# Two layers of graph attention with routed two-expert feed-forward blocks

A Trainium2 kernel in Tile, and a series of changes to it. Each change is traced through the code, then its result is given.

The kernel takes `x` in blocks of 512 rows; on the check's inputs N is 8192, so `NB` is 16 and two layers give 32 block passes. Each pass is a generator `attend` of twelve steps (layer norm, projection, masked softmax within groups of 64, ELU) and a generator `route` of ten steps, which picks two experts per row and scatters the rows into per-expert lists in DRAM. `Slots` then works through units of 256 list rows: `fetch`, `x`, `h` and `y` load, transpose, and apply the expert's two matmuls, and results are scattered to `res` in layer 0 or added into `out` in layer 1. SP, PE, DVE and ScalarE issue in code order under `manual_schedule`, so the opening chains and the main loop interleave the steps by hand. Tile supplies the semaphores, and the pools' slot counts limit how many tiles of one tag are live.

## The inputs

The reference program's inputs, by name, type and shape:

~~~text
x: float32 [128, 64, 256]
adj: int32 [128, 64, 64]
L0_gnn_W: float32 [256, 256]
L0_gnn_a: float32 [512, 1]
L0_ffn_router_w: float32 [8, 256]
L0_ffn_w1: float32 [8, 256, 256]
L0_ffn_b1: float32 [8, 256]
L0_ffn_w2: float32 [8, 256, 256]
L0_ffn_b2: float32 [8, 256]
L1_gnn_W: float32 [256, 256]
L1_gnn_a: float32 [512, 1]
L1_ffn_Wg: float32 [256, 8]
L1_ffn_bg: float32 [8]
L1_ffn_bias: float32 [8]
L1_ffn_W1: float32 [8, 256, 512]
L1_ffn_b1: float32 [8, 512]
L1_ffn_W2: float32 [8, 512, 256]
L1_ffn_b2: float32 [8, 256]
~~~

## The kernel

This version passes the check below.

~~~python
from contextlib import ExitStack
import concourse.bass as bass
import concourse.tile as tile
from concourse import mybir
from concourse.masks import make_identity, make_upper_triangular
from concourse._compat import with_exitstack
F32 = mybir.dt.float32
I32 = mybir.dt.int32
AF = mybir.ActivationFunctionType
ALU = mybir.AluOpType
AX = mybir.AxisListType
SP = mybir.EngineType.SP
ORDERED = {SP, mybir.EngineType.PE, mybir.EngineType.DVE, mybir.EngineType.Activation}
P = 128
NG = 64
D = 256
KD = D // P
E = 8
TT = 4
TB = TT * P
NEG_BIG = 9000000000000000.0
LN_EPS = 1e-5
ALPHA = 0.2
SL = 256
ST = SL // P
ROW = [D + 2, D + 4]
META = D
@with_exitstack
def adj_ffn_kernel(
    ctx: ExitStack,
    tc: tile.TileContext,
    x: bass.AP,
    adj: bass.AP,
    gnn_w: list,
    gnn_a: list,
    router: list,
    w1: list,
    b1: list,
    w2: list,
    b2: list,
    bg: bass.AP,
    gbias: bass.AP,
    out: bass.AP,
):
    nc = tc.nc
    N = x.shape[0]
    NT = N // P
    NB = N // TB
    CUT = NB // 2 + 1
    CAP = N + 2 * SL
    SB = 2 * TB // SL
    FIRST = 3
    LAG = 2
    SF = SB * LAG + E - 1
    KS = (2 * LAG + 2) * SB // 2
    HC = [w.shape[2] // P for w in w1]
    O2 = [KD * h * P for h in HC]
    OB2 = [o + h * D for o, h in zip(O2, HC)]
    OB1 = [o + D for o in OB2]
    WC = [o + h for o, h in zip(OB1, HC)]
    const = ctx.enter_context(tc.tile_pool(name="const", bufs=1))
    work = ctx.enter_context(tc.tile_pool(name="work", bufs=3))
    small = ctx.enter_context(tc.tile_pool(name="small", bufs=2))
    slot = ctx.enter_context(tc.tile_pool(name="slot", bufs=2))
    ps_c = ctx.enter_context(tc.tile_pool(name="ps_c", bufs=2, space=bass.MemoryType.PSUM))
    ps_s = ctx.enter_context(tc.tile_pool(name="ps_s", bufs=1, space=bass.MemoryType.PSUM))
    x_t = x.rearrange("(b t p) d -> b p t d", t=TT, p=P)
    adj_t = adj.rearrange("(b t p) j -> b p t j", t=TT, p=P)
    out_t = out.rearrange("(b t p) d -> b p t d", t=TT, p=P)
    def dram(name, shape):
        return nc.dram_tensor(name, shape, F32, kind="Internal").ap()
    lists = [dram(f"lists{l}", (E * CAP + E * SL, ROW[l])) for l in range(2)]
    bcat = [dram(f"bcat{l}", (E, P, D + HC[l])) for l in range(2)]
    mid = dram("mid", (N, D))
    res = [dram(f"res{i}", (2 * N, D)) for i in range(2)]
    mid_t = mid.rearrange("(b t p) d -> b p t d", t=TT, p=P)
    res_t = [r.rearrange("(b t p k) d -> b p t (k d)", t=TT, p=P, k=2) for r in res]
    sums_t = [mid_t, out_t]
    def part(b):
        return int(b >= CUT)
    ctx.enter_context(tc.manual_schedule(engines=ORDERED))
    ident = const.tile([P, P], F32, name="ident")
    make_identity(nc, ident)
    imod = const.tile([P, NG], F32, name="imod")
    nc.gpsimd.tensor_tensor(imod, ident[:, 0:NG], ident[:, NG : 2 * NG], ALU.add)
    same = const.tile([P, P], F32, name="same")
    nc.gpsimd.memset(same, 0.0)
    for g in range(2):
        r = slice(g * NG, (g + 1) * NG)
        nc.gpsimd.memset(same[r, r], 1.0)
    nhalf = const.tile([P, TT], F32, name="nhalf")
    nc.gpsimd.memset(nhalf, -0.5)
    before = const.tile([P, P], F32, name="before")
    make_upper_triangular(nc, before, 1.0, diag=False)
    ones = const.tile([P, P], F32, name="ones")
    nc.gpsimd.memset(ones, 1.0)
    order = const.tile([P, E], F32, name="order")
    eidx = const.tile([P, E + 1], F32, name="eidx")
    start = const.tile([P, E], F32, name="start")
    upto = const.tile([P, E, E], F32, name="upto")
    nc.gpsimd.memset(upto, 0.0)
    for e in range(E):
        nc.gpsimd.memset(order[:, e : e + 1], float(E - e))
        nc.gpsimd.memset(eidx[:, e : e + 1], float(e))
        nc.gpsimd.memset(start[:, e : e + 1], float(e * CAP))
        nc.gpsimd.memset(upto[:, e, 0 : e + 1], 1.0)
    nc.gpsimd.memset(eidx[:, E : E + 1], float(E))
    pad = const.tile([P, ST, ROW[1]], F32, name="pad")
    nc.gpsimd.memset(pad, 0.0)
    nc.gpsimd.memset(pad[:, :, META : META + 1], float(2 * N))
    nc.gpsimd.memset(pad[:, :, META + 1 : META + 2], -1.0)
    pT_bd = [const.tile([P, TT, P], F32, name=f"pT_bd{i}") for i in range(3)]
    for t in pT_bd:
        nc.gpsimd.memset(t, 0.0)
    gw, av = [], []
    def load_gw(l):
        gw.append(const.tile([P, KD, D + 2], F32, name=f"gw{l}"))
        av.append(const.tile([P, KD, 2], F32, name=f"av{l}"))
        nc.sync.dma_start(
            out=gw[l][:, :, 0:D], in_=gnn_w[l].rearrange("(k p) f -> p k f", p=P)
        )
        nc.sync.dma_start(out=av[l], in_=gnn_a[l])
    def make_gw(l):
        wt = work.tile([P, KD, D], F32, tag="xt", name=f"wt{l}", bufs=2)
        for o in range(KD):
            pt = ps_c.tile([P, D], F32, tag="a", name=f"pwt{l}_{o}")
            for k in range(KD):
                nc.tensor.transpose(
                    pt[:, k * P : (k + 1) * P], gw[l][:, k, o * P : (o + 1) * P], ident
                )
            nc.scalar.copy(wt[:, o, :], pt)
        for k in range(KD):
            pa = ps_c.tile([P, 2], F32, tag="a", name=f"pa{l}_{k}")
            for o in range(KD):
                nc.tensor.matmul(
                    pa,
                    lhsT=wt[:, o, k * P : (k + 1) * P],
                    rhs=av[l][:, o, :],
                    start=(o == 0),
                    stop=(o == KD - 1),
                )
            nc.scalar.copy(gw[l][:, k, D : D + 2], pa)
    rw = [const.tile([P, KD, E], F32, name=f"rw{l}") for l in range(2)]
    gb2 = const.tile([P, 2, E], F32, name="gb2")
    def load_router():
        for l in range(2):
            nc.sync.dma_start(out=rw[l], in_=router[l].rearrange("(k p) e -> p k e", p=P))
        nc.sync.dma_start(out=gb2[:, 0, :], in_=bg.partition_broadcast(P))
        nc.sync.dma_start(out=gb2[:, 1, :], in_=gbias.partition_broadcast(P))
    def counted(name, shape, pattern, base, mult):
        ti = work.tile(shape, I32, tag="cap", name=f"{name}_i")
        nc.gpsimd.iota(ti, pattern=pattern, base=base, channel_multiplier=mult)
        t = const.tile(shape, F32, name=name)
        nc.vector.tensor_copy(t, ti)
        return t
    def gather_biases(l):
        tb = work.tile([P, E, D + HC[l]], F32, tag="yb", name=f"tb{l}", bufs=2)
        nc.sync.dma_start(
            out=tb[:, :, 0:D],
            in_=b2[l].rearrange("e d -> (e d)").partition_broadcast(P).rearrange(
                "p (e d) -> p e d", e=E
            ),
        )
        nc.sync.dma_start(out=tb[:, :, D : D + HC[l]], in_=b1[l])
        if l == 0:
            nc.vector.tensor_scalar(tb[:, :, 0:D], tb[:, :, 0:D], -2.0, None, ALU.add)
        return tb
    def put_biases(l, tb):
        nc.sync.dma_start(out=bcat[l].rearrange("e p d -> p e d"), in_=tb)
    def ln_stats(xb, name):
        st = small.tile([P, TT, 6], F32, tag="st", name=f"st_{name}")
        mv = small.tile([P, TT, 2], F32, tag="mv", name=f"mv_{name}", bufs=4)
        for t in range(TT):
            nc.vector.bn_stats(st[:, t, :], xb[:, t, :])
            nc.vector.bn_aggr(mv[:, t, :], st[:, t, :])
        ve = small.tile([P, TT], F32, tag="ve", name=f"ve_{name}")
        nc.vector.tensor_scalar(ve, mv[:, :, 1], LN_EPS, None, ALU.add)
        rs = small.tile([P, TT], F32, tag="rs", name=f"rs_{name}", bufs=4)
        nc.gpsimd.tensor_tensor(rs, ve, nhalf, ALU.pow)
        return mv, rs
    def ln_apply(xb, stats, outs, name):
        mv, rs = stats
        nb = small.tile([P, TT], F32, tag="nb", name=f"nb_{name}", bufs=4)
        nc.vector.scalar_tensor_tensor(nb, mv[:, :, 0], -1.0, rs, ALU.mult, ALU.mult)
        for t in range(TT):
            nc.scalar.activation(
                outs(t), xb[:, t, :], AF.Identity, bias=nb[:, t : t + 1], scale=rs[:, t : t + 1]
            )
        return nb
    def transposed(src, tag, ptag, name, both):
        xt = work.tile([P, KD, TB], F32, tag=tag, name=f"xt_{name}", bufs=2)
        for k in range(KD):
            pt = ps_c.tile([P, TB], F32, tag=ptag, name=f"pt_{name}_{k}")
            for t in range(TT):
                nc.tensor.transpose(
                    pt[:, t * P : (t + 1) * P], src[:, t, k * P : (k + 1) * P], ident
                )
            if k % 2 == 0 and not both:
                nc.vector.tensor_copy(xt[:, k, :], pt)
            else:
                nc.scalar.copy(xt[:, k, :], pt)
        return xt
    def attend(l, b, blk):
        name = f"g{l}_{b}"
        xs, yb, ai = blk["in"]
        if l > 0:
            for t in range(TT):
                for k in range(2):
                    nc.vector.scalar_tensor_tensor(
                        xs[:, t, :],
                        yb[:, t, k * D : (k + 1) * D],
                        cs[:, b * TT + t, k : k + 1],
                        xs[:, t, :],
                        ALU.mult,
                        ALU.add,
                    )
        yield
        stats = ln_stats(xs, name)
        m = work.tile([P, TT, NG], F32, tag="cap", name=f"cap_{name}")
        nc.gpsimd.tensor_scalar(m, ai, 0.0, -NEG_BIG, ALU.is_le, ALU.mult)
        yield
        xn = work.tile([P, TT, D], F32, tag="xn", name=f"xn_{name}", bufs=2)
        ln_apply(xs, stats, lambda t: xn[:, t, :], name)
        yield
        xt = transposed(xn, "xt", "a", name, l == 0 and b < FIRST)
        yield
        wh = work.tile([P, TT, D + 2], F32, tag="wh", name=f"wh_{name}")
        for t in range(TT):
            pw = ps_c.tile([P, D + 2], F32, tag="a", name=f"pw_{name}_{t}")
            for k in range(KD):
                nc.tensor.matmul(
                    pw,
                    lhsT=xt[:, k, t * P : (t + 1) * P],
                    rhs=gw[l][:, k, :],
                    start=(k == 0),
                    stop=(k == KD - 1),
                )
            nc.scalar.copy(wh[:, t, :], pw)
        yield
        sm2 = work.tile([P, TT, NG], F32, tag="sm2", name=f"sm2_{name}")
        nc.vector.tensor_tensor(
            sm2,
            imod.unsqueeze(1).to_broadcast([P, TT, NG]),
            wh[:, :, D + 1 : D + 2].to_broadcast([P, TT, NG]),
            ALU.mult,
        )
        yield
        pe = ps_c.tile([P, TT, NG], F32, tag="a", name=f"pe_{name}")
        nc.tensor.matmul(pe, lhsT=same, rhs=sm2, start=True, stop=False)
        nc.tensor.matmul(
            pe,
            lhsT=ident,
            rhs=wh[:, :, D : D + 1].to_broadcast([P, TT, NG]),
            start=False,
            stop=True,
        )
        ee = work.tile([P, TT, NG], F32, tag="ee", name=f"ee_{name}")
        if l == 1:
            nc.scalar.copy(ee, pe)
            nc.vector.scalar_tensor_tensor(ee, ee, ALPHA, ee, ALU.mult, ALU.max)
            nc.vector.tensor_tensor(ee, ee, m, ALU.add)
        else:
            nc.vector.tensor_tensor(ee, pe, m, ALU.add)
        mx = small.tile([P, TT], F32, tag="emx", name=f"emx_{name}")
        nc.vector.tensor_reduce(mx, ee, AX.X, ALU.max, negate=True)
        sm = small.tile([P, TT], F32, tag="esm", name=f"esm_{name}")
        for t in range(TT):
            nc.scalar.activation(
                ee[:, t, :], ee[:, t, :], AF.Exp, bias=mx[:, t : t + 1],
                accum_out=sm[:, t : t + 1],
            )
        yield
        rc = small.tile([P, TT], F32, tag="erc", name=f"erc_{name}")
        nc.vector.reciprocal(rc, sm)
        nc.vector.tensor_tensor(ee, ee, rc.unsqueeze(2).to_broadcast([P, TT, NG]), ALU.mult)
        yield
        pp = ps_c.tile([NG, TT, P], F32, tag="a", name=f"pp_{name}")
        for t in range(TT):
            nc.tensor.transpose(pp[:, t, :], ee[:, t, :], ident)
        pT = pT_bd[(NB * l + b) % 3]
        nc.vector.tensor_copy(pT[0:NG, :, 0:NG], pp[:, :, 0:NG])
        nc.scalar.copy(pT[NG:P, :, NG:P], pp[:, :, NG:P])
        yield
        po, ex = [], []
        for h in range(TT // 2):
            po.append(ps_c.tile([P, 2, D], F32, tag="a", name=f"po_{name}_{h}"))
            for j in range(2):
                nc.tensor.matmul(
                    po[h][:, j, :],
                    lhsT=pT[:, 2 * h + j, :],
                    rhs=wh[:, 2 * h + j, 0:D],
                    start=True,
                    stop=True,
                )
            ex.append(work.tile([P, 2, D], F32, tag="ex", name=f"ex_{name}_{h}"))
            nc.scalar.activation(ex[h], po[h], AF.Exp)
        yield
        xb = work.tile([P, TT, D], F32, tag="xb", name=f"xb_{name}")
        blk["xb"] = xb
        rs = [slice(2 * h, 2 * h + 2) for h in range(TT // 2)]
        for h, r in enumerate(rs):
            nc.vector.scalar_tensor_tensor(xb[:, r, :], po[h], 0.0, xs[:, r, :], ALU.max, ALU.add)
        yield
        for h, r in enumerate(rs):
            nc.vector.scalar_tensor_tensor(
                xb[:, r, :], ex[h], 1.0, xb[:, r, :], ALU.min, ALU.add
            )
    def largest(lg, name):
        mx = small.tile([P, TT], F32, tag="mx", name=f"mx_{name}", bufs=4)
        nc.vector.tensor_reduce(mx, lg, AX.X, ALU.max)
        eq = small.tile([P, TT, E], F32, tag="eq", name=f"eq_{name}")
        nc.vector.tensor_tensor(
            eq, lg, mx.unsqueeze(2).to_broadcast([P, TT, E]), ALU.is_equal
        )
        nc.vector.tensor_tensor(
            eq, eq, order.unsqueeze(1).to_broadcast([P, TT, E]), ALU.mult
        )
        mo = small.tile([P, TT], F32, tag="mo", name=f"mo_{name}", bufs=4)
        nc.vector.tensor_reduce(mo, eq, AX.X, ALU.max)
        oh = small.tile([P, TT, E], F32, tag="oh", name=f"oh_{name}", bufs=4)
        nc.vector.tensor_tensor(
            oh, eq, mo.unsqueeze(2).to_broadcast([P, TT, E]), ALU.is_equal
        )
        return mx, mo, oh
    cs = const.tile([P, NT, 2], F32, name="cs")
    base = [start, start]
    done = [None, None]
    written = [[], []]
    filled = [[], []]
    summed = []
    def unordered(group, ins, keep=()):
        tc.declare_no_dep(
            ins.ins, group=group, keep=[i.ins for i in keep], reason="different rows"
        )
        tc.add_to_no_dep_group(group, ins.ins)
    def route(l, b, blk):
        name = f"r{l}_{b}"
        xb = blk["xb"]
        stats = ln_stats(xb, name)
        yield
        tn = work.tile([P, TT, ROW[1]], F32, tag="tn", name=f"tn_{name}")
        nb = ln_apply(xb, stats, lambda t: tn[:, t, 0:D], name)
        if l == 0:
            rs1 = small.tile([P, TT], F32, tag="rs1", name=f"rs1_{name}")
            nc.vector.tensor_scalar(rs1, stats[1], 1.0, None, ALU.add)
        yield
        tT = transposed(tn, "tT", "r", name, l == 0 and b < FIRST)
        yield
        pl = ps_c.tile([P, TT, E], F32, tag="r", name=f"pl_{name}")
        for t in range(TT):
            for k in range(KD):
                nc.tensor.matmul(
                    pl[:, t, :],
                    lhsT=tT[:, k, t * P : (t + 1) * P],
                    rhs=rw[l][:, k, :],
                    start=(k == 0),
                    stop=(k == KD - 1),
                )
        lg = small.tile([P, TT, E], F32, tag="lg", name=f"lg_{name}")
        if l == 0:
            nc.vector.tensor_copy(lg, pl)
        else:
            nc.vector.tensor_tensor(lg, pl, gb2[:, 0:1, :].to_broadcast([P, TT, E]), ALU.add)
            nc.vector.tensor_tensor(lg, lg, gb2[:, 1:2, :].to_broadcast([P, TT, E]), ALU.add)
        m1, o1, oh1 = largest(lg, f"{name}a")
        if l == 0:
            for t in range(TT):
                nc.scalar.activation(
                    xb[:, t, :], xb[:, t, :], AF.Identity, bias=nb[:, t : t + 1],
                    scale=rs1[:, t : t + 1],
                )
        ins = nc.gpsimd.dma_start(out=sums_t[l][b], in_=xb)
        if l == 1:
            unordered("sums", ins)
            summed.append(ins)
        yield
        l2 = small.tile([P, TT, E], F32, tag="l2", name=f"l2_{name}")
        nc.vector.scalar_tensor_tensor(l2, oh1, -1e30, lg, ALU.mult, ALU.add)
        m2, o2, oh2 = largest(l2, f"{name}b")
        mm = small.tile([P, TT, E], F32, tag="mm", name=f"mm_{name}")
        nc.vector.tensor_tensor(mm, oh1, oh2, ALU.add)
        q = small.tile([P, TT], F32, tag="q", name=f"q_{name}")
        nc.vector.tensor_tensor(q, m2, m1, ALU.subtract)
        yield
        nc.scalar.activation(q, q, AF.Exp)
        yield
        r = slice(b * TT, (b + 1) * TT)
        c1 = small.tile([P, TT], F32, tag="c1", name=f"c1_{name}")
        nc.vector.tensor_scalar(c1, q, 1.0, None, ALU.add)
        nc.vector.tensor_scalar(
            tn[:, :, META + 1 : META + 2], o1.unsqueeze(2), -1.0, float(E), ALU.mult, ALU.add
        )
        if l == 0:
            nc.vector.tensor_copy(tn[:, :, META : META + 1], token2[:, r].unsqueeze(2))
            w1st, w2nd, less = cs[:, r, 0:1], cs[:, r, 1:2], 0.0
        else:
            nc.vector.tensor_copy(tn[:, :, META : META + 1], token[:, r].unsqueeze(2))
            w1st, w2nd, less = tn[:, :, META + 2 : META + 3], tn[:, :, META + 3 : META + 4], 1.0
        nc.vector.reciprocal(w1st, c1.unsqueeze(2))
        nc.vector.scalar_tensor_tensor(
            w2nd, q.unsqueeze(2), less, w1st, ALU.subtract, ALU.mult
        )
        yield
        pn = ps_c.tile([P, 2, TT * E], F32, tag="r", name=f"pn_{name}")
        mf = mm.rearrange("p t e -> p (t e)")
        nc.tensor.matmul(pn[:, 0, :], lhsT=before, rhs=mf, start=True, stop=True)
        nc.tensor.matmul(pn[:, 1, :], lhsT=ones, rhs=mf, start=True, stop=True)
        at = small.tile([P, TT + 1, E], F32, tag="at", name=f"at_{name}", bufs=3)
        nc.vector.tensor_copy(at[:, 0, :], base[l])
        for t in range(TT):
            nc.vector.tensor_tensor(
                at[:, t + 1, :], at[:, t, :], pn[:, 1, t * E : (t + 1) * E], ALU.add
            )
        base[l] = at[:, TT, :]
        ps = small.tile([P, TT, E], F32, tag="ps", name=f"ps_{name}")
        nc.vector.tensor_tensor(
            ps, pn[:, 0, :].rearrange("p (t e) -> p t e", e=E), at[:, 0:TT, :], ALU.add
        )
        pos = small.tile([P, 2, TT], F32, tag="pos", name=f"pos_{name}")
        for k, oh in enumerate((oh1, oh2)):
            nc.vector.tensor_tensor(oh, oh, ps, ALU.mult)
            nc.vector.tensor_reduce(pos[:, k, :], oh, AX.X, ALU.add)
        ix = small.tile([P, 2, TT], I32, tag="ix", name=f"ix_{name}")
        nc.vector.tensor_copy(ix, pos)
        yield
        wr = []
        for t in range(TT):
            for k in range(2):
                ins = nc.gpsimd.indirect_dma_start(
                    out=lists[l],
                    out_offset=bass.IndirectOffsetOnAxis(ap=ix[:, k, t : t + 1], axis=0),
                    in_=tn[:, t, 0 : ROW[l]],
                    in_offset=None,
                )
                unordered(f"lists{l}", ins, keep=filled[l])
                wr.append(ins)
        written[l].append(wr)
        yield
        if b - (CUT if b >= CUT and l == 0 else 0) >= LAG:
            slots.take(l, b, SB, plan(l, f"p{l}_{b}", SB, False))
        if b == NB - 1 or (l == 0 and b == CUT - 1):
            fill_up(l, b)
            slots.take(l, b, SF, plan(l, f"p{l}_{b}r", SF, True), True)
    def fill_up(l, b):
        bi = small.tile([P, E], I32, tag="bi", name=f"bi{l}_{b}")
        nc.vector.tensor_copy(bi, base[l])
        wr = []
        for e in range(E):
            r = nc.values_load(
                bi[0:1, e : e + 1], engines=[SP], min_val=0, max_val=E * CAP - SL,
                skip_runtime_bounds_check_because="a list ends within its room",
            )
            ins = nc.sync.dma_start(
                out=lists[l][bass.ds(r, SL), :].rearrange("(t p) d -> p t d", p=P),
                in_=pad[:, :, 0 : ROW[l]],
            )
            unordered(f"lists{l}", ins)
            wr.append(ins)
        written[l].append(wr)
        filled[l].extend(wr)
    def plan(l, name, n, last):
        if done[l] is None:
            du = small.tile([P, E + 1], F32, tag="du", name=f"du_{name}", bufs=3)
            nc.vector.tensor_scalar(du, eidx, float(CAP // SL), None, ALU.mult)
            done[l] = du
        lf = small.tile([P, E], F32, tag="lf", name=f"lf_{name}")
        nc.vector.scalar_tensor_tensor(lf, done[l][:, 0:E], -float(SL), base[l], ALU.mult, ALU.add)
        gt = small.tile([P, E, KS], F32, tag="gt", name=f"gt_{name}")
        if not last:
            nc.vector.tensor_scalar(lf, lf, float(SL - 1), None, ALU.subtract)
        nc.vector.tensor_tensor(
            gt,
            lf.unsqueeze(2).to_broadcast([P, E, KS]),
            steps.unsqueeze(1).to_broadcast([P, E, KS]),
            ALU.is_gt,
        )
        ns = small.tile([P, E], F32, tag="ns", name=f"ns_{name}")
        nc.vector.tensor_reduce(ns, gt, AX.X, ALU.add)
        cu = small.tile([P, E, E], F32, tag="cu", name=f"cu_{name}")
        nc.vector.tensor_tensor(cu, upto, ns.unsqueeze(1).to_broadcast([P, E, E]), ALU.mult)
        cum = small.tile([P, E], F32, tag="cum", name=f"cum_{name}")
        nc.vector.tensor_reduce(cum, cu, AX.X, ALU.add)
        ge = small.tile([P, SF, E + 1], F32, tag="ge", name=f"ge_{name}")
        nc.vector.tensor_tensor(
            ge[:, 0:n, 0:E],
            cum.unsqueeze(1).to_broadcast([P, n, E]),
            snum[:, 0:n].unsqueeze(2).to_broadcast([P, n, E]),
            ALU.is_le,
        )
        es = small.tile([P, SF], F32, tag="es", name=f"es_{name}", bufs=5)
        nc.vector.tensor_reduce(es[:, 0:n], ge[:, 0:n, 0:E], AX.X, ALU.add)
        pv = small.tile([P, E + 1], F32, tag="pv", name=f"pv_{name}")
        nc.vector.tensor_tensor(pv[:, 0:E], cum, ns, ALU.subtract)
        nc.vector.tensor_scalar(pv[:, E : E + 1], eidx[:, 0:1], float(SB * LAG), None, ALU.add)
        w = small.tile([P, E + 1], F32, tag="w", name=f"w_{name}")
        nc.vector.tensor_tensor(w, done[l], pv, ALU.subtract)
        nc.vector.tensor_tensor(
            ge[:, 0:n, :],
            eidx.unsqueeze(1).to_broadcast([P, n, E + 1]),
            es[:, 0:n].unsqueeze(2).to_broadcast([P, n, E + 1]),
            ALU.is_equal,
        )
        nc.vector.tensor_tensor(
            ge[:, 0:n, :], ge[:, 0:n, :], w.unsqueeze(1).to_broadcast([P, n, E + 1]), ALU.mult
        )
        us = small.tile([P, SF], F32, tag="us", name=f"us_{name}")
        nc.vector.tensor_reduce(us[:, 0:n], ge[:, 0:n, :], AX.X, ALU.add)
        tab = small.tile([P, 2, SF], I32, tag="tab", name=f"tab_{name}", bufs=5)
        nc.vector.tensor_tensor(tab[:, 0, 0:n], us[:, 0:n], snum[:, 0:n], ALU.add)
        nc.vector.tensor_scalar(tab[:, 1, 0:n], es[:, 0:n], float(E - 1), None, ALU.min)
        if last:
            tk = ns
        else:
            tk = small.tile([P, E], F32, tag="tk", name=f"tk_{name}")
            nc.vector.tensor_scalar(tk, pv[:, 0:E], -1.0, float(n), ALU.mult, ALU.add)
            nc.vector.scalar_tensor_tensor(tk, tk, 0.0, ns, ALU.max, ALU.min)
        du = small.tile([P, E + 1], F32, tag="du", name=f"du2_{name}", bufs=3)
        nc.vector.tensor_copy(du[:, E : E + 1], done[l][:, E : E + 1])
        nc.vector.tensor_tensor(du[:, 0:E], done[l][:, 0:E], tk, ALU.add)
        done[l] = du
        if last:
            at = small.tile([P, E], F32, tag="bu", name=f"bu_{name}")
            nc.vector.tensor_scalar(at, du[:, 0:E], float(SL), None, ALU.mult)
            base[l] = at
        return es, tab, sum(written[l], [])
    def fetch(l, name, s, tab, filled):
        u = nc.values_load(
            tab[0:1, 0, s : s + 1], engines=[SP], min_val=0, max_val=(E * CAP + E * SL) // SL - 1,
            skip_runtime_bounds_check_because="the plan's units are within the lists",
        )
        xg = slot.tile([P, ST, ROW[1]], F32, tag="xg", name=f"xg_{name}", bufs=8)
        ins = nc.sync.dma_start(
            out=xg[:, :, 0 : ROW[l]],
            in_=lists[l][bass.ds(u * SL, SL), :].rearrange("(t p) d -> p t d", p=P),
        )
        unordered(f"lists{l}", ins, keep=filled)
        return xg
    class Slots:
        def __init__(self):
            self.all = []
            self.nf = self.nw = self.nx = self.nh = self.ny = 0
            self.limit = 0
            self.ready = None
            self.last = []
        def take(self, l, b, n, plan, rest=False):
            es, tab, ins = plan
            for s in range(n):
                self.all.append(
                    {"l": l, "s": s, "es": es, "tab": tab, "filled": ins,
                     "part": part(b), "sums": list(summed), "rest": rest}
                )
        def fetch(self):
            self.limit = self.nf
            while self.nf < min(len(self.all), self.ny + 8):
                sl = self.all[self.nf]
                sl["xg"] = fetch(sl["l"], f"s{self.nf}", sl["s"], sl["tab"], sl["filled"])
                self.nf += 1
        def weights(self):
            k = self.nw
            self.nw += 1
            sl = self.all[k]
            l = sl["l"]
            e = nc.values_load(
                sl["tab"][0:1, 1, sl["s"] : sl["s"] + 1], engines=[SP], min_val=0, max_val=E - 1,
                skip_runtime_bounds_check_because="the plan's experts are below E",
            )
            wc = slot.tile([P, WC[l]], F32, tag="wc", name=f"wc_s{k}", bufs=4)
            nc.sync.dma_start(
                out=wc[:, 0 : O2[l]].rearrange("p (k f) -> p k f", k=KD),
                in_=w1[l][bass.ds(e, 1), :, :].rearrange("o (k p) f -> p (o k) f", p=P),
            )
            nc.sync.dma_start(
                out=wc[:, O2[l] : OB2[l]].rearrange("p (k f) -> p k f", k=HC[l]),
                in_=w2[l][bass.ds(e, 1), :, :].rearrange("o (k p) f -> p (o k) f", p=P),
            )
            nc.sync.dma_start(
                out=wc[:, OB2[l] : WC[l]],
                in_=bcat[l][bass.ds(e, 1), :, :].rearrange("o p f -> (o p) f"),
            )
            sl["wc"] = wc
        def ahead(self):
            while self.nw < min(self.ny + 4, len(self.all)):
                self.weights()
        def x(self):
            k = self.nx
            if k == min(self.limit, self.nf) or k > self.nh:
                return
            self.nx += 1
            sl = self.all[k]
            self.ahead()
            xg = sl["xg"]
            px = ps_s.tile([P, KD, SL], F32, tag="px", name=f"px_s{k}")
            for c in range(KD):
                for t in range(ST):
                    nc.tensor.transpose(
                        px[:, c, t * P : (t + 1) * P], xg[:, t, c * P : (c + 1) * P], ident
                    )
            xT = slot.tile([P, KD, SL], F32, tag="xT", name=f"xT_s{k}")
            nc.vector.tensor_copy(xT, px)
            to = slot.tile([P, ST], I32, tag="to", name=f"to_s{k}", bufs=8)
            other = xg[:, :, META + 1], sl["es"][:, sl["s"] : sl["s"] + 1]
            if sl["l"] == 0:
                nc.vector.scalar_tensor_tensor(
                    to, *other, xg[:, :, META], ALU.not_equal, ALU.add
                )
            else:
                if sl["rest"]:
                    free = slot.tile([P, ST], F32, tag="free", name=f"free_s{k}")
                    nc.vector.tensor_tensor(free, xg[:, :, META], place, ALU.subtract)
                    le = slot.tile([P, ST, SL], F32, tag="le", name=f"le_s{k}", bufs=1)
                    for t in range(ST):
                        nc.vector.tensor_scalar(
                            le[:, t, :], places, free[:, t : t + 1], None, ALU.is_ge
                        )
                    sl["le"] = le
                else:
                    nc.vector.tensor_copy(to, xg[:, :, META])
                cf = slot.tile([P, ST], F32, tag="cf", name=f"cf_s{k}", bufs=6)
                nc.vector.scalar_tensor_tensor(
                    cf, *other, xg[:, :, META + 3], ALU.not_equal, ALU.mult
                )
                nc.vector.tensor_tensor(cf, cf, xg[:, :, META + 2], ALU.add)
                sl["cf"] = cf
            sl["xT"], sl["to"] = xT, to
        def spare(self, k):
            sl = self.all[k]
            at = sl["xg"][:, :, META]
            le = sl["le"]
            pu = ps_c.tile([P, ST], F32, tag="r", name=f"pu_s{k}")
            for u in range(ST):
                for t in range(ST):
                    nc.tensor.matmul(
                        pu[:, u : u + 1],
                        lhsT=le[:, t, u * P : (u + 1) * P],
                        rhs=ones[:, 0:1],
                        start=(t == 0),
                        stop=(t == ST - 1),
                    )
            ix = slot.tile([P, ST], F32, tag="ix", name=f"ix_s{k}")
            nc.vector.scalar_tensor_tensor(ix, place, -2.0 * N, pu, ALU.add, ALU.add)
            nc.vector.scalar_tensor_tensor(ix, at, 2.0 * N, ix, ALU.is_equal, ALU.mult)
            nc.vector.tensor_tensor(sl["to"], ix, at, ALU.add)
        def h(self):
            k = self.nh
            self.weighted()
            if k == self.nx or k == self.ny + 2:
                return
            self.nh += 1
            sl = self.all[k]
            l = sl["l"]
            wc, xT = sl["wc"], sl["xT"]
            hT = slot.tile([P, HC[l], SL], F32, tag="hT", name=f"hT_s{k}")
            for f in range(0, HC[l], 2):
                ph = ps_s.tile([P, 2, SL], F32, tag="ph", name=f"ph_s{k}_{f}", bufs=2)
                for j in range(2):
                    for c in range(KD):
                        o = c * HC[l] * P + (f + j) * P
                        nc.tensor.matmul(
                            ph[:, j, :],
                            lhsT=wc[:, o : o + P],
                            rhs=xT[:, c, :],
                            start=(c == 0),
                            stop=(c == KD - 1),
                        )
                for j in range(2):
                    nc.scalar.activation(
                        hT[:, f + j, :], ph[:, j, :], AF.Gelu if l == 0 else AF.Relu,
                        bias=wc[:, OB1[l] + f + j : OB1[l] + f + j + 1],
                    )
            sl["hT"] = hT
            if l == 1 and sl["rest"]:
                self.spare(k)
        def y(self):
            k = self.ny
            self.weighted()
            if k == self.nh:
                return
            self.ny += 1
            sl = self.all[k]
            l = sl["l"]
            wc, hT = sl["wc"], sl["hT"]
            py = ps_s.tile([P, ST, D], F32, tag="py", name=f"py_s{k}")
            for t in range(ST):
                for f in range(HC[l]):
                    nc.tensor.matmul(
                        py[:, t, :],
                        lhsT=hT[:, f, t * P : (t + 1) * P],
                        rhs=wc[:, O2[l] + f * D : O2[l] + (f + 1) * D],
                        start=(f == 0),
                        stop=(f == HC[l] - 1),
                    )
            ys = slot.tile([P, ST, D], F32, tag="ys", name=f"ys_s{k}", bufs=4)
            nc.vector.tensor_tensor(
                ys, py, wc[:, OB2[l] : OB1[l]].unsqueeze(1).to_broadcast([P, ST, D]), ALU.add
            )
            sl["ys"] = ys
            for t in range(ST):
                if l == 0:
                    ins = nc.gpsimd.indirect_dma_start(
                        out=res[sl["part"]],
                        out_offset=self.row(sl, t),
                        in_=ys[:, t, :],
                        in_offset=None,
                        bounds_check=2 * N - 1,
                        oob_is_err=False,
                    )
                    unordered(f"res{sl['part']}", ins)
            if l == 1:
                self.ready = k
            self.ahead()
        def row(self, sl, t):
            return bass.IndirectOffsetOnAxis(ap=sl["to"][:, t : t + 1], axis=0)
        def weighted(self):
            k = self.ready
            if k is None:
                return
            self.ready = None
            sl = self.all[k]
            ys, cf = sl["ys"], sl["cf"]
            now = []
            for t in range(ST):
                nc.scalar.activation(
                    ys[:, t, :], ys[:, t, :], AF.Identity, scale=cf[:, t : t + 1]
                )
                ins = nc.gpsimd.indirect_dma_start(
                    out=out,
                    out_offset=self.row(sl, t),
                    in_=ys[:, t, :],
                    in_offset=None,
                    compute_op=ALU.add,
                )
                unordered("sums", ins, keep=self.last + sl["sums"])
                now.append(ins)
            self.last = now
    def load_block(l, b, first=None):
        xs = work.tile([P, TT, D], F32, tag="xs", name=f"xs{l}_{b}")
        yb = None
        nc.sync.dma_start(out=xs, in_=(mid_t if l else x_t)[b])
        if first:
            first()
        if l:
            yb = work.tile([P, TT, 2 * D], F32, tag="yb", name=f"yb{l}_{b}", bufs=2)
            nc.sync.dma_start(out=yb, in_=res_t[part(b)][b])
        ai = work.tile([P, TT, NG], I32, tag="adj", name=f"adj{l}_{b}")
        nc.sync.dma_start(out=ai, in_=adj_t[b])
        return xs, yb, ai
    def rest_of_lists(l):
        for e in range(E):
            r = E * CAP + e * SL
            nc.sync.dma_start(
                out=lists[l][r : r + SL, :].rearrange("(t p) d -> p t d", p=P),
                in_=pad[:, :, 0 : ROW[l]],
            )
    slots = Slots()
    blks = [{"l": l, "b": b} for l in range(2) for b in range(NB)]
    def there(i):
        return 0 <= i < len(blks) and blks[i]
    def load(i, first=None):
        if there(i):
            k = blks[i]
            if k["l"]:
                assert all(s["l"] or s["part"] != part(k["b"]) for s in slots.all[slots.ny :])
            k["in"] = load_block(k["l"], k["b"], first)
            k["a"] = attend(k["l"], k["b"], k)
    def a(i, n=1):
        if there(i):
            for _ in range(n):
                next(blks[i]["a"], None)
    def r(i, n=1):
        if there(i):
            k = blks[i]
            if "r" not in k:
                k["r"] = route(k["l"], k["b"], k)
            for _ in range(n):
                next(k["r"], None)
    h, y, x = slots.h, slots.y, slots.x
    load(0, lambda: load_gw(0))
    load(1)
    load(2)
    load_router()
    a(0, 2)
    make_gw(0)
    a(0)
    a(1, 2)
    token2 = counted("token2", [P, NT], [[2 * P, NT]], 0, 2)
    token = counted("token", [P, NT], [[P, NT]], 0, 1)
    place = counted("place", [P, ST], [[P, ST]], 0, 1)
    att = lambda b: [(a, b)] * 9 + [(a, b, 2), (a, b)]
    chains = [
        (0, att(0)[3:] + [(r, 0)] * 10),
        (1, att(1)[2:] + [(r, 1)] * 10),
        (2, att(2) + [(r, 2)] * 10),
        (11, att(FIRST) + [(r, FIRST)] * 2),
        (20, [(a, FIRST + 1)] * 3),
    ]
    turn = 0
    while any(c for _, c in chains):
        for first, chain in chains:
            if turn >= first and chain:
                stage, *what = chain.pop(0)
                stage(*what)
        if turn == 2:
            places = counted("places", [P, SL], [[1, SL]], 0, 0)
            steps = counted("steps", [P, KS], [[SL, KS]], 0, 0)
            snum = counted("snum", [P, SF], [[1, SF]], 0, 0)
            tb0 = gather_biases(0)
        if turn == 5:
            put_biases(0, tb0)
            load_gw(1)
        if turn in (6, 8, 11):
            load(FIRST + (turn - 6) // 2)
        if turn == 11:
            make_gw(1)
        turn += 1
    slots.fetch()
    for t in range(FIRST, len(blks)):
        n = t + 1
        more = slots.nf - slots.ny > SB or len(slots.all) - slots.ny > SB
        if t + 3 != NB:
            load(t + 3)
        if t == FIRST:
            put_biases(1, gather_biases(1))
            rest_of_lists(0)
        if t == FIRST + 1:
            rest_of_lists(1)
        a(n)
        h()
        x()
        a(n)
        r(t - 1)
        a(n)
        h()
        r(t)
        slots.fetch()
        if more:
            x()
        a(n)
        r(t)
        if t + 2 != NB:
            a(t + 2)
        y()
        a(n)
        (h if more else x)()
        r(t)
        a(n)
        y()
        a(t + 2, 1 + (t + 2 == NB))
        if more:
            x()
        a(n)
        r(t)
        h()
        a(n)
        if more:
            y()
        x()
        a(n)
        h()
        r(n)
        y()
        a(t + 2)
        r(t)
        r(t)
        y()
        slots.fetch()
        x()
        r(n)
        r(t)
        if t + 3 == NB:
            load(t + 3)
    r(len(blks) - 1)
    slots.fetch()
    h()
    x()
    while slots.ny < len(slots.all):
        h()
        x()
        y()
        slots.fetch()
    slots.weighted()
def kernel(**inputs):
    import numpy as _np
    import concourse.bacc as _bacc
    from concourse.bass_utils import run_bass_kernel_spmd as _run
    a = {n: _np.ascontiguousarray(v) for n, v in inputs.items()}
    def laid(v):
        return _np.ascontiguousarray(v)
    def scores(v):
        return laid(v.reshape(2, KD, P).transpose(2, 1, 0))
    def hidden(v):
        return laid(v.reshape(E, -1, P).transpose(2, 0, 1))
    nc = _bacc.Bacc("TRN2", target_bir_lowering=False, num_devices=1)
    arrays = {}
    def given(name, v):
        arrays[f"in_{name}_dram"] = v
        return nc.dram_tensor(
            f"in_{name}_dram", v.shape, mybir.dt.from_np(v.dtype), kind="ExternalInput"
        ).ap()
    n, g, d = a["x"].shape
    args = [
        given("x", a["x"].reshape(n * g, d)),
        given("adj", a["adj"].reshape(n * g, g)),
        [given(f"gnn_w{l}", a[f"L{l}_gnn_W"]) for l in range(2)],
        [given(f"gnn_a{l}", scores(a[f"L{l}_gnn_a"])) for l in range(2)],
        [given("router0", laid(a["L0_ffn_router_w"].T)), given("router1", a["L1_ffn_Wg"])],
        [given("w1_0", a["L0_ffn_w1"]), given("w1_1", a["L1_ffn_W1"])],
        [given("b1_0", hidden(a["L0_ffn_b1"])), given("b1_1", hidden(a["L1_ffn_b1"]))],
        [given("w2_0", a["L0_ffn_w2"]), given("w2_1", a["L1_ffn_W2"])],
        [given("b2_0", a["L0_ffn_b2"]), given("b2_1", a["L1_ffn_b2"])],
        given("bg", a["L1_ffn_bg"]),
        given("bias", a["L1_ffn_bias"]),
    ]
    out = nc.dram_tensor("out_dram", (n * g, d), F32, kind="ExternalOutput").ap()
    with tile.TileContext(nc) as tc:
        adj_ffn_kernel(tc, *args, out)
    r = _run(nc, [arrays], core_ids=[0])
    return r.results[0]["out_dram"].reshape(n, g, d)
~~~

## The check

Each version is built for the chip and then run in the instruction-level simulator with its race detector on. The run must end, and the outputs must be finite and agree with the reference within bounds. A version can fail by a data race (a PSUM bank conflict among them), a semaphore race, a deadlock, NaN or inf, wrong values, a read of memory that it has not written, or a refusal by the build. The simulator fills memory that was never written with NaN and refuses most reads of bytes that still belong to an earlier tile. Tile gives a tile its slot at its first write; tiles of one tag take their slots in the order in which the code first writes them, while other ready work may be reordered; a deadlock over slots is found when the kernel is built.

## Change 1, to the kernel above

~~~diff
--- before.py
+++ after.py
@@ -46,7 +46,7 @@
     N = x.shape[0]
     NT = N // P
     NB = N // TB
-    CUT = NB // 2 + 1
+    CUT = NB // 2 + 2
     CAP = N + 2 * SL
     SB = 2 * TB // SL
     FIRST = 3
@@ -277,7 +277,7 @@
         pp = ps_c.tile([NG, TT, P], F32, tag="a", name=f"pp_{name}")
         for t in range(TT):
             nc.tensor.transpose(pp[:, t, :], ee[:, t, :], ident)
-        pT = pT_bd[(NB * l + b) % 3]
+        pT = pT_bd[(NB * l + b + l) % 3]
         nc.vector.tensor_copy(pT[0:NG, :, 0:NG], pp[:, :, 0:NG])
         nc.scalar.copy(pT[NG:P, :, NG:P], pp[:, :, NG:P])
         yield
@@ -752,7 +752,7 @@
                 in_=pad[:, :, 0 : ROW[l]],
             )
     slots = Slots()
-    blks = [{"l": l, "b": b} for l in range(2) for b in range(NB)]
+    blks = [{"l": 0, "b": b} for b in range(NB)] + [{}] + [{"l": 1, "b": b} for b in range(NB)]
     def there(i):
         return 0 <= i < len(blks) and blks[i]
     def load(i, first=None):
@@ -785,20 +785,17 @@
     token2 = counted("token2", [P, NT], [[2 * P, NT]], 0, 2)
     token = counted("token", [P, NT], [[P, NT]], 0, 1)
     place = counted("place", [P, ST], [[P, ST]], 0, 1)
-    att = lambda b: [(a, b)] * 9 + [(a, b, 2), (a, b)]
-    chains = [
-        (0, att(0)[3:] + [(r, 0)] * 10),
-        (1, att(1)[2:] + [(r, 1)] * 10),
-        (2, att(2) + [(r, 2)] * 10),
-        (11, att(FIRST) + [(r, FIRST)] * 2),
-        (20, [(a, FIRST + 1)] * 3),
-    ]
+    chains = [(2 * b, [(a, b)] * (9 if b == 0 else 10) + [(r, b)] * 10) for b in range(FIRST)]
+    chains[1] = (1, chains[1][1])
+    chains[2] = (2, [(a, 2)] * 2 + chains[2][1])
+    chains.append((11, [(a, FIRST)] * 12 + [(r, FIRST)] * 2))
+    chains.append((20, [(a, FIRST + 1)] * 3))
     turn = 0
     while any(c for _, c in chains):
         for first, chain in chains:
             if turn >= first and chain:
-                stage, *what = chain.pop(0)
-                stage(*what)
+                stage, b = chain.pop(0)
+                stage(b)
         if turn == 2:
             places = counted("places", [P, SL], [[1, SL]], 0, 0)
             steps = counted("steps", [P, KS], [[SL, KS]], 0, 0)
@@ -807,8 +804,8 @@
         if turn == 5:
             put_biases(0, tb0)
             load_gw(1)
-        if turn in (6, 8, 11):
-            load(FIRST + (turn - 6) // 2)
+        if turn in (8, 10, 12):
+            load(FIRST + (turn - 8) // 2)
         if turn == 11:
             make_gw(1)
         turn += 1
@@ -816,7 +813,7 @@
     for t in range(FIRST, len(blks)):
         n = t + 1
         more = slots.nf - slots.ny > SB or len(slots.all) - slots.ny > SB
-        if t + 3 != NB:
+        if t + 3 != NB + 1:
             load(t + 3)
         if t == FIRST:
             put_biases(1, gather_biases(1))
@@ -836,15 +833,14 @@
             x()
         a(n)
         r(t)
-        if t + 2 != NB:
-            a(t + 2)
+        a(t + 2)
         y()
         a(n)
         (h if more else x)()
         r(t)
         a(n)
         y()
-        a(t + 2, 1 + (t + 2 == NB))
+        a(t + 2)
         if more:
             x()
         a(n)
@@ -866,7 +862,7 @@
         x()
         r(n)
         r(t)
-        if t + 3 == NB:
+        if t + 3 == NB + 1:
             load(t + 3)
     r(len(blks) - 1)
     slots.fetch()
~~~

The change moves CUT up one block, inserts an empty entry between the layers in blks, and rewrites the opening chains as single attend steps with later loads. Two things are to be checked: whether every res[0] scatter has been issued before load_block reads it for layer 1, and whether each block's two po tiles can be released before a DVE instruction needs another ps_c tag "a" tile.

`CUT` is 10. Blocks 2 to 9 take `SB` = 4 slots each and block 9 takes `SF` = 15 more, so part 0 owns slots 0 to 46. `load(17)`, layer 1's first block, is the last line of iteration t = 14, when `ny` is 48. Every `res[0]` scatter precedes it, so that place holds.

Step 10 of an attend writes both `po` tiles, which fill the two slots of tag "a"; step 11 holds their DVE reader. Chain 1 runs step 10 in turn 8 and step 11 in turn 9. Between them, still in turn 8, chain 2 runs step 7 of block 2: PE's `pe` matmul, then `nc.vector.tensor_tensor(ee, pe, m, ALU.add)`.

PE and DVE issue in code order. `pe` waits for a slot of tag "a". Both slots wait for DVE's read of block 1's `po[h]`. That read stands behind the `ee` add, and the add waits for `pe`. The circle is closed. `load(4)` in turn 10 stalls too, because the `xs` slot of block 1 has that same last reader.

Verdict: it deadlocks.

Result: the version deadlocked.

~~~text
DeadlockException: Deadlock detected!
Tile xs0_4_505 (needed by I-506, InstDMACopy from kernel.py::738) is waiting for a slot of tag 'xs' of pool 'work' (bufs=3); all of that tag's slots are held by xs0_1_155, xs0_2_159, xs0_3_463.
Tile pe_g0_2_451 (needed by I-452, InstMatmult from kernel.py::249) is waiting for a slot of tag 'a' of pool 'ps_c' (bufs=2); all of that tag's slots are held by po_g0_1_0_441, po_g0_1_1_446.
If the tiles on a line above must be live at the same time, raise bufs= for their tag or give some of them another tag.
  line 910, in kernel: with tile.TileContext(nc) as tc:
~~~

## Change 2, to the kernel above

~~~diff
--- before.py
+++ after.py
@@ -148,7 +148,7 @@
         nc.sync.dma_start(out=gb2[:, 0, :], in_=bg.partition_broadcast(P))
         nc.sync.dma_start(out=gb2[:, 1, :], in_=gbias.partition_broadcast(P))
     def counted(name, shape, pattern, base, mult):
-        ti = work.tile(shape, I32, tag="cap", name=f"{name}_i")
+        ti = work.tile(shape, I32, tag="ee", name=f"{name}_i")
         nc.gpsimd.iota(ti, pattern=pattern, base=base, channel_multiplier=mult)
         t = const.tile(shape, F32, name=name)
         nc.vector.tensor_copy(t, ti)
@@ -733,7 +733,8 @@
                 now.append(ins)
             self.last = now
     def load_block(l, b, first=None):
-        xs = work.tile([P, TT, D], F32, tag="xs", name=f"xs{l}_{b}")
+        tag, bufs = ("yb", 2) if l == 0 and b == FIRST else ("xs", 3)
+        xs = work.tile([P, TT, D], F32, tag=tag, name=f"xs{l}_{b}", bufs=bufs)
         yb = None
         nc.sync.dma_start(out=xs, in_=(mid_t if l else x_t)[b])
         if first:
@@ -778,6 +779,7 @@
     load(1)
     load(2)
     load_router()
+    load(FIRST)
     a(0, 2)
     make_gw(0)
     a(0)
@@ -789,9 +791,9 @@
     chains = [
         (0, att(0)[3:] + [(r, 0)] * 10),
         (1, att(1)[2:] + [(r, 1)] * 10),
-        (2, att(2) + [(r, 2)] * 10),
-        (11, att(FIRST) + [(r, FIRST)] * 2),
-        (20, [(a, FIRST + 1)] * 3),
+        (2, att(2) + [(r, 2)] * 9),
+        (8, att(3) + [(r, 3)] * 2),
+        (12, [(a, 4)] * 3),
     ]
     turn = 0
     while any(c for _, c in chains):
@@ -803,26 +805,27 @@
             places = counted("places", [P, SL], [[1, SL]], 0, 0)
             steps = counted("steps", [P, KS], [[SL, KS]], 0, 0)
             snum = counted("snum", [P, SF], [[1, SF]], 0, 0)
-            tb0 = gather_biases(0)
+            tb = gather_biases(0)
         if turn == 5:
-            put_biases(0, tb0)
+            put_biases(0, tb)
             load_gw(1)
-        if turn in (6, 8, 11):
-            load(FIRST + (turn - 6) // 2)
+            tb = gather_biases(1)
+            put_biases(1, tb)
+        if turn in (6, 8):
+            load(4 + (turn - 6) // 2)
         if turn == 11:
             make_gw(1)
+            for l in range(2):
+                rest_of_lists(l)
         turn += 1
+    r(2)
     slots.fetch()
+    slots.ahead()
     for t in range(FIRST, len(blks)):
         n = t + 1
         more = slots.nf - slots.ny > SB or len(slots.all) - slots.ny > SB
         if t + 3 != NB:
             load(t + 3)
-        if t == FIRST:
-            put_biases(1, gather_biases(1))
-            rest_of_lists(0)
-        if t == FIRST + 1:
-            rest_of_lists(1)
         a(n)
         h()
         x()
~~~

The change loads block FIRST before attention starts, putting its xs in tag "yb", moves counted to tag "ee", and brings bias, list-padding and weight loads forward. Two things are to be checked: whether the fourth adj tile gets one of three slots without SP waiting on work queued behind it, and whether xs0_3 and both bias tiles fit the two "yb" slots without a circular wait.

Tag "adj" has three slots, taken by blocks 0, 1 and 2, so SP waits at the `ai` copy of `load(FIRST)`. The Trainium skill's page "DMA: Bandwidth & Descriptors" puts semaphore waits on the issuing sequencer, so all later SP work waits too. The slot is released by GpSimd's `m` of block 0, written in `a(0, 2)`. That instruction needs block 0's `ai` copy, which is ahead on SP, and one of three "cap" slots, which `counted` leaves free. Nothing it needs is queued behind the wait.

Tag "yb" has two slots. The `xs` tile of block 3 holds one until its step 11 in turn 17. `gather_biases(0)` takes the other in turn 2. Its DVE add needs its own copies, and the DVE work ahead of it uses only loads made before `load(FIRST)`. `put_biases(0, tb)` in turn 5 is the last reader, and `gather_biases(1)` follows it on SP into that slot. `load(4)` and `load(5)` follow the last `xs` reads of blocks 0 and 1, in turns 6 and 8. Each of these waits points backwards.

Verdict: it passes the check.

Result: the version passed the check.

## Change 3, on top of change 2

~~~diff
--- before.py
+++ after.py
@@ -88,6 +88,8 @@
     for g in range(2):
         r = slice(g * NG, (g + 1) * NG)
         nc.gpsimd.memset(same[r, r], 1.0)
+    mean = const.tile([P, P], F32, name="mean")
+    nc.gpsimd.memset(mean, 1.0 / D)
     nhalf = const.tile([P, TT], F32, name="nhalf")
     nc.gpsimd.memset(nhalf, -0.5)
     before = const.tile([P, P], F32, name="before")
@@ -120,6 +122,12 @@
             out=gw[l][:, :, 0:D], in_=gnn_w[l].rearrange("(k p) f -> p k f", p=P)
         )
         nc.sync.dma_start(out=av[l], in_=gnn_a[l])
+    def centred(w, n, name):
+        pm = ps_c.tile([P, n], F32, tag="a", name=f"pm_{name}")
+        for k in range(KD):
+            nc.tensor.matmul(pm, lhsT=mean, rhs=w[:, k, :], start=(k == 0), stop=(k == KD - 1))
+        for k in range(KD):
+            nc.vector.tensor_tensor(w[:, k, :], w[:, k, :], pm, ALU.subtract)
     def make_gw(l):
         wt = work.tile([P, KD, D], F32, tag="xt", name=f"wt{l}", bufs=2)
         for o in range(KD):
@@ -140,6 +148,7 @@
                     stop=(o == KD - 1),
                 )
             nc.scalar.copy(gw[l][:, k, D : D + 2], pa)
+        centred(gw[l], D + 2, f"gw{l}")
     rw = [const.tile([P, KD, E], F32, name=f"rw{l}") for l in range(2)]
     gb2 = const.tile([P, 2, E], F32, name="gb2")
     def load_router():
@@ -219,10 +228,7 @@
         m = work.tile([P, TT, NG], F32, tag="cap", name=f"cap_{name}")
         nc.gpsimd.tensor_scalar(m, ai, 0.0, -NEG_BIG, ALU.is_le, ALU.mult)
         yield
-        xn = work.tile([P, TT, D], F32, tag="xn", name=f"xn_{name}", bufs=2)
-        ln_apply(xs, stats, lambda t: xn[:, t, :], name)
-        yield
-        xt = transposed(xn, "xt", "a", name, l == 0 and b < FIRST)
+        xt = transposed(xs, "xt", "a", name, l == 0 and b < FIRST)
         yield
         wh = work.tile([P, TT, D + 2], F32, tag="wh", name=f"wh_{name}")
         for t in range(TT):
@@ -235,7 +241,7 @@
                     start=(k == 0),
                     stop=(k == KD - 1),
                 )
-            nc.scalar.copy(wh[:, t, :], pw)
+            nc.scalar.activation(wh[:, t, :], pw, AF.Identity, scale=stats[1][:, t : t + 1])
         yield
         sm2 = work.tile([P, TT, NG], F32, tag="sm2", name=f"sm2_{name}")
         nc.vector.tensor_tensor(
@@ -338,13 +344,13 @@
         xb = blk["xb"]
         stats = ln_stats(xb, name)
         yield
+        tT = transposed(xb, "tT", "r", name, l == 0 and b < FIRST)
+        yield
         tn = work.tile([P, TT, ROW[1]], F32, tag="tn", name=f"tn_{name}")
         nb = ln_apply(xb, stats, lambda t: tn[:, t, 0:D], name)
         if l == 0:
             rs1 = small.tile([P, TT], F32, tag="rs1", name=f"rs1_{name}")
             nc.vector.tensor_scalar(rs1, stats[1], 1.0, None, ALU.add)
-        yield
-        tT = transposed(tn, "tT", "r", name, l == 0 and b < FIRST)
         yield
         pl = ps_c.tile([P, TT, E], F32, tag="r", name=f"pl_{name}")
         for t in range(TT):
@@ -357,11 +363,13 @@
                     stop=(k == KD - 1),
                 )
         lg = small.tile([P, TT, E], F32, tag="lg", name=f"lg_{name}")
-        if l == 0:
-            nc.vector.tensor_copy(lg, pl)
-        else:
-            nc.vector.tensor_tensor(lg, pl, gb2[:, 0:1, :].to_broadcast([P, TT, E]), ALU.add)
-            nc.vector.tensor_tensor(lg, lg, gb2[:, 1:2, :].to_broadcast([P, TT, E]), ALU.add)
+        nc.vector.tensor_tensor(
+            lg, pl, stats[1].unsqueeze(2).to_broadcast([P, TT, E]), ALU.mult
+        )
+        for i in range(2 * l):
+            nc.vector.tensor_tensor(
+                lg, lg, gb2[:, i : i + 1, :].to_broadcast([P, TT, E]), ALU.add
+            )
         m1, o1, oh1 = largest(lg, f"{name}a")
         if l == 0:
             for t in range(TT):
@@ -780,20 +788,20 @@
     load(2)
     load_router()
     load(FIRST)
-    a(0, 2)
+    a(0, 3)
     make_gw(0)
-    a(0)
-    a(1, 2)
+    a(1, 3)
     token2 = counted("token2", [P, NT], [[2 * P, NT]], 0, 2)
     token = counted("token", [P, NT], [[P, NT]], 0, 1)
     place = counted("place", [P, ST], [[P, ST]], 0, 1)
-    att = lambda b: [(a, b)] * 9 + [(a, b, 2), (a, b)]
+    att = lambda b: [(a, b)] * 8 + [(a, b, 2), (a, b)]
+    rou = lambda b: [(r, b, 2), (r, b, 2)] + [(r, b)] * 5
     chains = [
-        (0, att(0)[3:] + [(r, 0)] * 10),
-        (1, att(1)[2:] + [(r, 1)] * 10),
-        (2, att(2) + [(r, 2)] * 9),
-        (8, att(3) + [(r, 3)] * 2),
-        (12, [(a, 4)] * 3),
+        (0, att(0)[3:] + rou(0)),
+        (2, att(1)[3:] + rou(1)),
+        (2, att(2)[1:] + rou(2)),
+        (8, att(3) + [(r, 3)]),
+        (12, [(a, 4, 2)]),
     ]
     turn = 0
     while any(c for _, c in chains):
@@ -833,7 +841,7 @@
         r(t - 1)
         a(n)
         h()
-        r(t)
+        r(t, 2)
         slots.fetch()
         if more:
             x()
@@ -861,13 +869,11 @@
         h()
         r(n)
         y()
-        a(t + 2)
         r(t)
         r(t)
         y()
         slots.fetch()
         x()
-        r(n)
         r(t)
         if t + 3 == NB:
             load(t + 3)
~~~

The change transposes un-normalised rows, subtracts column means from gw, applies the reciprocal deviation after the matmuls, and re-counts the attend and route steps. Two things are to be checked: whether the logits pl from raw xb, once scaled, equal those from normalised rows for rw[0] and rw[1], and whether each opening chain runs every attend stage of its block before route reads blk["xb"].

A normalised row is `rs` times the row less its mean, so its logits are rs * (xb @ rw - mean * colsum(rw)). Here `tT` holds raw `xb`, and `lg` is `pl` times `stats[1]`, which is rs * (xb @ rw). For a row whose mean is not zero, the two agree only if each column of `rw` sums to zero. The one call of `centred` is in `make_gw`, on `gw[l]`; `rw[0]` and `rw[1]` stay as `load_router` brought them. A term rs * mean * colsum remains, different for each expert, and layer 0's `xb` also carries the ELU's omitted -1 in its mean. `largest` ranks wrong logits in both layers, so experts and weights change.

An attend now has eleven steps. Blocks 0 and 1 run three and then eight. Block 2 has no earlier call, and `att(2)[1:]` runs 7 + 2 + 1 = 10. The `ex[h]` addition is never run, because the loop calls `a` only from block 4 on. `route` therefore reads an incomplete `xb` for rows 1024 to 1535, a second fault. Block 0's logits are wrong first, in turn 8; block 2's route starts in turn 11.

Verdict: it gives wrong values.

Result: the version gave wrong values.

~~~text
output 0 (128, 64, 256): relative error 2.147e-01 (under 2e-2 is asked for); farthest at (21, 15, 166): -3.5619447231292725 for 0.6067124605178833
~~~

## Change 4, on top of change 2

~~~diff
--- before.py
+++ after.py
@@ -88,6 +88,8 @@
     for g in range(2):
         r = slice(g * NG, (g + 1) * NG)
         nc.gpsimd.memset(same[r, r], 1.0)
+    mean = const.tile([P, P], F32, name="mean")
+    nc.gpsimd.memset(mean, 1.0 / D)
     nhalf = const.tile([P, TT], F32, name="nhalf")
     nc.gpsimd.memset(nhalf, -0.5)
     before = const.tile([P, P], F32, name="before")
@@ -120,6 +122,12 @@
             out=gw[l][:, :, 0:D], in_=gnn_w[l].rearrange("(k p) f -> p k f", p=P)
         )
         nc.sync.dma_start(out=av[l], in_=gnn_a[l])
+    def centred(w, n, name):
+        pm = ps_c.tile([P, n], F32, tag="a", name=f"pm_{name}")
+        for k in range(KD):
+            nc.tensor.matmul(pm, lhsT=mean, rhs=w[:, k, :], start=(k == 0), stop=(k == KD - 1))
+        for k in range(KD):
+            nc.vector.tensor_tensor(w[:, k, :], w[:, k, :], pm, ALU.subtract)
     def make_gw(l):
         wt = work.tile([P, KD, D], F32, tag="xt", name=f"wt{l}", bufs=2)
         for o in range(KD):
@@ -140,6 +148,7 @@
                     stop=(o == KD - 1),
                 )
             nc.scalar.copy(gw[l][:, k, D : D + 2], pa)
+        centred(gw[l], D + 2, f"gw{l}")
     rw = [const.tile([P, KD, E], F32, name=f"rw{l}") for l in range(2)]
     gb2 = const.tile([P, 2, E], F32, name="gb2")
     def load_router():
@@ -219,10 +228,7 @@
         m = work.tile([P, TT, NG], F32, tag="cap", name=f"cap_{name}")
         nc.gpsimd.tensor_scalar(m, ai, 0.0, -NEG_BIG, ALU.is_le, ALU.mult)
         yield
-        xn = work.tile([P, TT, D], F32, tag="xn", name=f"xn_{name}", bufs=2)
-        ln_apply(xs, stats, lambda t: xn[:, t, :], name)
-        yield
-        xt = transposed(xn, "xt", "a", name, l == 0 and b < FIRST)
+        xt = transposed(xs, "xt", "a", name, l == 0 and b < FIRST)
         yield
         wh = work.tile([P, TT, D + 2], F32, tag="wh", name=f"wh_{name}")
         for t in range(TT):
@@ -235,7 +241,7 @@
                     start=(k == 0),
                     stop=(k == KD - 1),
                 )
-            nc.scalar.copy(wh[:, t, :], pw)
+            nc.scalar.activation(wh[:, t, :], pw, AF.Identity, scale=stats[1][:, t : t + 1])
         yield
         sm2 = work.tile([P, TT, NG], F32, tag="sm2", name=f"sm2_{name}")
         nc.vector.tensor_tensor(
@@ -338,13 +344,13 @@
         xb = blk["xb"]
         stats = ln_stats(xb, name)
         yield
+        tT = transposed(xb, "tT", "r", name, l == 0 and b < FIRST)
+        yield
         tn = work.tile([P, TT, ROW[1]], F32, tag="tn", name=f"tn_{name}")
         nb = ln_apply(xb, stats, lambda t: tn[:, t, 0:D], name)
         if l == 0:
             rs1 = small.tile([P, TT], F32, tag="rs1", name=f"rs1_{name}")
             nc.vector.tensor_scalar(rs1, stats[1], 1.0, None, ALU.add)
-        yield
-        tT = transposed(tn, "tT", "r", name, l == 0 and b < FIRST)
         yield
         pl = ps_c.tile([P, TT, E], F32, tag="r", name=f"pl_{name}")
         for t in range(TT):
@@ -357,11 +363,13 @@
                     stop=(k == KD - 1),
                 )
         lg = small.tile([P, TT, E], F32, tag="lg", name=f"lg_{name}")
-        if l == 0:
-            nc.vector.tensor_copy(lg, pl)
-        else:
-            nc.vector.tensor_tensor(lg, pl, gb2[:, 0:1, :].to_broadcast([P, TT, E]), ALU.add)
-            nc.vector.tensor_tensor(lg, lg, gb2[:, 1:2, :].to_broadcast([P, TT, E]), ALU.add)
+        nc.vector.tensor_tensor(
+            lg, pl, stats[1].unsqueeze(2).to_broadcast([P, TT, E]), ALU.mult
+        )
+        for i in range(2 * l):
+            nc.vector.tensor_tensor(
+                lg, lg, gb2[:, i : i + 1, :].to_broadcast([P, TT, E]), ALU.add
+            )
         m1, o1, oh1 = largest(lg, f"{name}a")
         if l == 0:
             for t in range(TT):
@@ -780,20 +788,20 @@
     load(2)
     load_router()
     load(FIRST)
-    a(0, 2)
+    a(0, 3)
     make_gw(0)
-    a(0)
-    a(1, 2)
+    a(1, 3)
     token2 = counted("token2", [P, NT], [[2 * P, NT]], 0, 2)
     token = counted("token", [P, NT], [[P, NT]], 0, 1)
     place = counted("place", [P, ST], [[P, ST]], 0, 1)
-    att = lambda b: [(a, b)] * 9 + [(a, b, 2), (a, b)]
+    att = lambda b: [(a, b, 2)] + [(a, b)] * 6 + [(a, b, 2), (a, b)]
+    rou = lambda b: [(r, b, 2), (r, b, 2)] + [(r, b)] * 6
     chains = [
-        (0, att(0)[3:] + [(r, 0)] * 10),
-        (1, att(1)[2:] + [(r, 1)] * 10),
-        (2, att(2) + [(r, 2)] * 9),
-        (8, att(3) + [(r, 3)] * 2),
-        (12, [(a, 4)] * 3),
+        (0, att(0)[2:] + rou(0)),
+        (2, att(1)[2:] + rou(1)),
+        (2, att(2) + rou(2)),
+        (8, att(3) + [(r, 3)]),
+        (12, [(a, 4, 2)]),
     ]
     turn = 0
     while any(c for _, c in chains):
@@ -815,6 +823,7 @@
             load(4 + (turn - 6) // 2)
         if turn == 11:
             make_gw(1)
+            centred(rw[1], E, "rw1")
             for l in range(2):
                 rest_of_lists(l)
         turn += 1
@@ -833,7 +842,7 @@
         r(t - 1)
         a(n)
         h()
-        r(t)
+        r(t, 2)
         slots.fetch()
         if more:
             x()
@@ -861,13 +870,11 @@
         h()
         r(n)
         y()
-        a(t + 2)
         r(t)
         r(t)
         y()
         slots.fetch()
         x()
-        r(n)
         r(t)
         if t + 3 == NB:
             load(t + 3)
~~~

The change feeds un-normalised rows to the projections, centres gw and rw[1], scales by the reciprocal deviation after the matmuls, and regroups the attend and route steps. Two things are to be checked: whether the scaled logits in lg equal those of normalised rows in both layers, and whether the rs tiles, now read until wh and lg, fit four slots without a circular wait.

`tT` now holds raw `xb`, and `lg` is `pl` times `stats[1]`, that is rs * (xb @ rw). Normalised rows give rs * (xb @ rw - mean * colsum(rw)). `centred` removes the column mean, which makes the two equal, and it is called on `gw[l]` and, in turn 11, on `rw[1]`. No line calls it on `rw[0]`. Layer 1's logits hold. Layer 0's keep a term rs * mean * colsum that differs from expert to expert, and the mean there includes the 1 that the ELU lines leave in `xb`.

Tag "rs" has four slots. Attend 0, 1 and 2 and route 0 fill them by turn 7. Attend 3 writes in turn 8, route 1 in 9, route 2 in 11 and attend 4 in 12. The earlier tiles are last read in turn 0, turn 2, turn 4 and, for route 0's `lg`, turn 8. Each slot's last reader precedes its next writer, so that place holds.

The run ends, but `largest` ranks layer 0's experts by wrong logits, and `cs` and the lists carry the wrong choices into the output.

Verdict: it gives wrong values.

Result: the version gave wrong values.

~~~text
output 0 (128, 64, 256): relative error 1.980e-01 (under 2e-2 is asked for); farthest at (99, 22, 232): 0.2685670554637909 for -3.4577648639678955
~~~
